# A change to a kernel

A Trainium2 kernel in raw Bass. Each change is traced through the code before it is run; then its result is given, and at the end why.

## The inputs

From the reference program:

~~~python
kernel_name = 'mk_seq_preln_d4_jaxref_r8_6b16f7'
~~~

The reference program's inputs, by name, type and shape:

~~~text
L0_attn_x: float32 [8, 512, 128]
L0_attn_Wq: float32 [128, 128]
L0_attn_Wk: float32 [128, 64]
L0_attn_Wv: float32 [128, 64]
L0_attn_memory: float32 [64, 64]
L0_attn_memory_norm: float32 [64]
L0_attn_memory_weight: float32 [1]
L0_ffn_gate_v: float32 [8, 128]
L0_ffn_gate_g: float32 [8]
L0_ffn_gate_b: float32 [8]
L0_ffn_w1_v: float32 [8, 512, 128]
L0_ffn_w1_g: float32 [8, 512]
L0_ffn_b1: float32 [8, 512]
L0_ffn_w2_v: float32 [8, 128, 512]
L0_ffn_w2_g: float32 [8, 128]
L0_ffn_b2: float32 [8, 128]
L1_attn_qK: float32 [128, 128]
L1_attn_qV: float32 [128, 128]
L1_attn_kK: float32 [128, 128]
L1_attn_kV: float32 [128, 128]
L1_attn_vK: float32 [128, 128]
L1_attn_vV: float32 [128, 128]
L1_attn_pK: float32 [128, 128]
L1_attn_pV: float32 [128, 128]
L1_attn_fK: float32 [512, 128]
L1_attn_fV: float32 [512, 128]
L1_ffn_Wg: float32 [128, 6]
L1_ffn_bg: float32 [6]
L1_ffn_W1: float32 [6, 128, 256]
L1_ffn_b1: float32 [6, 256]
L1_ffn_W2: float32 [6, 256, 128]
L1_ffn_b2: float32 [6, 128]
L2_attn_fw_in_w: float32 [512, 128]
L2_attn_fw_conv_w: float32 [256, 1, 4]
L2_attn_fw_conv_b: float32 [256]
L2_attn_fw_xproj_w: float32 [40, 256]
L2_attn_fw_dt_w: float32 [256, 8]
L2_attn_fw_dt_b: float32 [256]
L2_attn_fw_Alog: float32 [256, 16]
L2_attn_fw_Dp: float32 [256]
L2_attn_fw_out_w: float32 [128, 256]
L2_attn_bw_in_w: float32 [512, 128]
L2_attn_bw_conv_w: float32 [256, 1, 4]
L2_attn_bw_conv_b: float32 [256]
L2_attn_bw_xproj_w: float32 [40, 256]
L2_attn_bw_dt_w: float32 [256, 8]
L2_attn_bw_dt_b: float32 [256]
L2_attn_bw_Alog: float32 [256, 16]
L2_attn_bw_Dp: float32 [256]
L2_attn_bw_out_w: float32 [128, 256]
L2_attn_proj_w: float32 [128, 256]
L2_attn_proj_b: float32 [128]
L2_attn_ln_w: float32 [128]
L2_attn_ln_b: float32 [128]
L2_ffn_gate_W: float32 [128, 8]
L2_ffn_W1: float32 [8, 128, 64]
L2_ffn_b1: float32 [8, 64]
L2_ffn_W2: float32 [8, 64, 128]
L2_ffn_b2: float32 [8, 128]
L2_ffn_Ws1: float32 [128, 64]
L2_ffn_bs1: float32 [64]
L2_ffn_Ws2: float32 [64, 128]
L2_ffn_bs2: float32 [128]
L2_ffn_route_scale: float32 []
L3_attn_Wq: float32 [128, 128]
L3_attn_Wk: float32 [128, 128]
L3_attn_Wv: float32 [128, 128]
L3_ffn_gate_w: float32 [16, 128]
L3_ffn_expert_bias: float32 [16]
L3_ffn_w_gate: float32 [16, 128, 128]
L3_ffn_w_up: float32 [16, 128, 128]
L3_ffn_w_down: float32 [16, 128, 128]
L3_ffn_shared_gate_w: float32 [128, 128]
L3_ffn_shared_up_w: float32 [128, 128]
L3_ffn_shared_down_w: float32 [128, 128]
~~~

## The kernel

This version passes the check below. Parts that the changes do not touch are left out, as marked.

~~~python
from contextlib import ExitStack
import concourse.bass as bass
from concourse import mybir
F32 = mybir.dt.float32
BF16 = mybir.dt.bfloat16
ALU = mybir.AluOpType
ACT = mybir.ActivationFunctionType
AX = mybir.AxisListType
P = 128
NB = 8
L = 512
T = NB * L
NT = T // P
TC = L // P
D = 128
SELW = 32
# ... lines 17 to 20 left out
def chunk(c):
    return bass.ds(c * L, L)
class Chain:
    def __init__(self, eng, sem, base=0):
# ... lines 25 to 29 left out
def alone(eng, S):
    eng.sem_inc(S.passed, 1)
def stage_setup(nc, S, inp, fs):
    pending, clears = S.pending, S.clears
    S.pending, S.clears, S.n_cleared = [], [], len(clears)
    with nc.Block() as block:
# ... lines 36 to 54 left out
        def _(pool):
# ... lines 56 to 59 left out
            nc.gpsimd.affine_select(out=S.ident[:, :], in_=S.ident[:, :], compare_op=ALU.not_equal, fill=1.0,
                                    base=0, pattern=[[-1, P]], channel_multiplier=1).then_inc(S.setup_step, 1)
def build_selectors(nc, S, pool):
    nc.gpsimd.tensor_copy(S.ident_b[:, :], S.ident[:, :])
    nc.gpsimd.memset(S.sel[:, :, :], 0.0).then_inc(S.setup_step, 1)
    for part in range(3):
        pool.wait_ge(S.setup_step, 3 + part)
        nc.gpsimd.affine_select(out=S.sel[:, :, :], in_=S.sel[:, :, :], compare_op=ALU.not_equal, fill=1.0,
                                base=-SELW * part, pattern=[[-1, SELW], [0, P]],
                                channel_multiplier=1).then_inc(S.setup_step, 1)
# ... lines 70 to 73 left out
def layer_norm(nc, S, src, dst, aside=None, affine=None):
    call = S.ln_calls
    S.ln_calls += 1
    pending, clears, primes = S.pending, S.clears, S.primes
    S.pending, S.clears, S.primes = [], [], []
    S.n_cleared += len(clears)
    n_cleared = S.n_cleared
    base = NB * call
    shifted = S.sem(f"ln_shifted{call}") if affine is not None else None
    with ExitStack() as ctx:
        def sb(name, shape, dt=F32):
            return ctx.enter_context(nc.sbuf_tensor(f"ln_{name}{call}", shape, dt))
# ... lines 86 to 100 left out
        def _(pe):
            def means(c):
                pe.wait_ge(S.ln_centered, base + c + 1)
                nc.tensor.matmul(ring[:, c % 4, :], S.mean_w[:, :], src[:, chunk(c)],
                                 start=True, stop=True).then_inc(S.ln_mean, 1)
            def variances(c):
                pe.wait_ge(S.ln_squared, base + c + 1)
# ... lines 108 to 123 left out
            pe.wait_ge(S.ln_centered, base + NB + 4)
            for c in range(NB):
                pe.wait_ge(S.ln_normed, base + c + 1)
# ... lines 127 to 131 left out
        def _(dve):
            for sem, count in primes:
                dve.sem_inc(sem, count)
            for c in range(NB):
                dve.wait_ge(S.ln_mean, base + c + 1)
# ... lines 137 to 159 left out
            for c in range(NB):
                dve.wait_ge(S.ln_spread, base + c + 1)
# ... lines 162 to 171 left out
        def _(act):
            for c in range(NB):
                act.wait_ge(S.ln_centered, base + c + 5)
                act.wait_ge(S.ln_var, base + c + 1)
                nc.scalar.activation(sq[c % 2][:, :], dst[:, chunk(c)], ACT.Square).then_inc(S.ln_squared, 1)
            act.wait_ge(S.ln_var, base + NB + 2)
# ... lines 178 to 180 left out
            if affine is not None:
                gain, offset = affine
                for c in range(NB):
                    act.wait_ge(S.ln_normed, base + c + 5)
# ... lines 185 to 194 left out
def layer_norm_twice(nc, S, src, once, twice):
    call = S.ln_calls
    S.ln_calls += 1
    pending, primes = S.pending, S.primes
    S.pending, S.primes = [], []
    clears, S.clears = S.clears, []
    S.n_cleared += len(clears)
    n_cleared = S.n_cleared
    base = NB * call
    eps_set = S.sem(f"ln2_eps{call}")
    with ExitStack() as ctx:
        def sb(name, shape, dt=F32):
            return ctx.enter_context(nc.sbuf_tensor(f"ln2_{name}{call}", shape, dt))
# ... lines 208 to 224 left out
        def _(pe):
            def means(c):
                pe.wait_ge(S.ln_centered, base + c + 1)
                nc.tensor.matmul(ring[:, c % 4, :], S.mean_w[:, :], src[:, chunk(c)],
                                 start=True, stop=True).then_inc(S.ln_mean, 1)
            def variances(c):
                pe.wait_ge(S.ln_squared, base + c + 1)
# ... lines 232 to 249 left out
            pe.wait_ge(S.ln_centered, base + NB + 4)
            for c in range(NB):
                if c >= 2:
                    pe.wait_ge(S.ln_normed, base + 4 + c - 1)
# ... lines 254 to 259 left out
        def _(dve):
# ... lines 261 to 263 left out
            for c in range(NB):
                dve.wait_ge(S.ln_mean, base + c + 1)
# ... lines 266 to 284 left out
            for c in range(NB):
                dve.wait_ge(S.ln_spread, base + c + 1)
# ... lines 287 to 290 left out
        def _(act):
            for c in range(NB):
                act.wait_ge(S.ln_centered, base + c + 5)
                act.wait_ge(S.ln_var, base + c + 1)
                nc.scalar.activation(sq[c % 2][:, :], once[:, chunk(c)], ACT.Square).then_inc(S.ln_squared, 1)
            act.wait_ge(S.ln_var, base + NB + 2)
# ... lines 297 to 304 left out
def mixture(nc, S, f):
# ... lines 306 to 320 left out
    call = S.ln_calls
    S.ln_calls += 1
    pending, clears, primes = S.pending, S.clears, S.primes
    S.pending, S.clears, S.primes = [], [], []
    S.n_cleared += len(clears)
    n_cleared = S.n_cleared
    base = NB * call
    h = S.h
    with ExitStack() as ctx:
        def sb(name, shape, dt=F32):
            return ctx.enter_context(nc.sbuf_tensor(f"{f.name}_{name}", shape, dt))
        def ps(name, shape):
            return ctx.enter_context(nc.psum_tensor(f"{f.name}_{name}", shape, F32))
# ... lines 334 to 373 left out
        def _(pe):
            def means(c):
                pe.wait_ge(S.ln_centered, base + c + 1)
                nc.tensor.matmul(ring[:, c % 4, :], S.mean_w[:, :], S.x[:, chunk(c)],
                                 start=True, stop=True).then_inc(S.ln_mean, 1)
            def variances(c):
                pe.wait_ge(S.ln_squared, base + c + 1)
# ... lines 381 to 388 left out
            def spread_root(c):
                pe.wait_ge(S.ln_normed, base + c + 1)
# ... lines 391 to 411 left out
            pe.wait_ge(S.ln_centered, base + NB + 4)
# ... lines 413 to 430 left out
            for n in range(NB * U + LAG):
                if n < NB * U:
                    c, u = divmod(n, U)
                    unit = f.units[u]
                    if n < HR:
                        pe.wait_ge(S.ln_normed, base + 8 + (2 * n + 2 if gated else n + 1))
# ... lines 437 to 445 left out
                if n >= LAG:
# ... lines 447 to 452 left out
                    nc.tensor.matmul(y[:, :], f.units[u].w2, s[:, (n - LAG) % R, :], start=(u == 0),
                                     stop=(u == U - 1 and f.b2 is None)).then_inc(f.used, 1)
# ... lines 455 to 475 left out
        def _(act):
# ... lines 477 to 487 left out
            for c in range(NB):
                act.wait_ge(S.ln_centered, base + c + 5)
                act.wait_ge(S.ln_var, base + c + 1)
                nc.scalar.activation(sq[c % 2][:, :], h[:, chunk(c)], ACT.Square).then_inc(S.ln_squared, 1)
            act.wait_ge(S.ln_var, base + NB + 2)
# ... lines 493 to 496 left out
            for n in range(NB * U):
# ... lines 498 to 503 left out
                nc.scalar.activation(a[:, n % R, :], hid[:, slot, :], f.func,
                                     bias=unit.bias if unit.bias is not None else 0.0,
                                     scale=unit.scale if unit.scale is not None else 1.0).then_inc(f.activated, 1)
# ... lines 507 to 509 left out
        def _(pool):
# ... lines 511 to 516 left out
            if f.b2 is not None:
                for c in range(NB):
                    pool.wait_ge(f.turned_copied, c + 1)
                    nc.gpsimd.tensor_copy(gates_f[:, chunk(c)], gates_b[:, chunk(c)]).then_inc(f.turned_copied_f, 1)
        @block.vector
        def _(dve):
            step = Chain(dve, f.step, f.prep_steps)
            def normalise(c):
                dve.wait_ge(f.logits_done, c + 1)
                dve.wait_ge(S.ln_spread, base + c + 1)
# ... lines 527 to 601 left out
            def add(c):
# ... lines 603 to 606 left out
                nc.vector.tensor_tensor(S.x[:, chunk(c)], S.x[:, chunk(c)], y[:, :], ALU.add).then_inc(f.added, 1)
            for sem, count in primes:
                dve.sem_inc(sem, count)
            for c in range(NB):
                dve.wait_ge(S.ln_mean, base + c + 1)
# ... lines 612 to 653 left out
H, DH = 16, 8
ROWS = 9 * DH
MAX_AT = 96
MASKED = -1e30
TWO_ONES = 1.0019378662109375
# ... lines 659 to 661 left out
def new_attention(nc, S, name, KVH, causal):
    a = Attention()
    a.name, a.KVH, a.causal = name, KVH, causal
    a.scale = float(DH) ** -0.5
    a.q_rows = nc.dram_tensor(f"{name}_q_rows", (H, 3 * DH, T), BF16).ap()
    a.k_rows = nc.dram_tensor(f"{name}_k_rows", (KVH, 3 * DH, T), BF16).ap()
    a.v = nc.dram_tensor(f"{name}_v_rows", (T, KVH * DH), F32).ap()
# ... lines 669 to 671 left out
def attention_semaphores(S):
    s, sem = State(), S.sem
    s.calls, s.causal = 0, 0
    s.stack = [[sem(f"at_stack{k}{g}") for g in range(4)] for k in range(2)]
    s.v_loaded = [sem("at_v0"), sem("at_v1")]
    s.ready = sem("at_ready")
    s.q_ready = sem("at_q_ready")
    s.k_ready = sem("at_k_ready")
# ... lines 680 to 692 left out
    s.pv_done = sem("at_pv_done")
    s.evacuated = sem("at_evacuated")
    s.pv_stored = [sem("at_pv_s0"), sem("at_pv_s1")]
# ... lines 696 to 701 stand in the diff
    s.calls += 1
    with ExitStack() as ctx:
        def sb(name, shape, dt=F32):
# ... lines 705 to 713 stand in the diff
        max_rest = sb("max_rest", [P, TC, 4])
        max_part = sb("max_part", [P, TC, 4, 4], BF16)
        max_row = [sb(f"max_row{k}", [16, L], BF16) for k in range(2)]
        pv_sb = [sb(f"pv_sb{k}", [P, L]) for k in range(2)]
        if a.causal:
            mask_q = sb("mask_q", [P, P], BF16)
            mask_k = sb("mask_k", [P, P], BF16)
# ... lines 721 to 724 left out
        TURN_AFTER = 4 if a.causal else 6
        if a.causal:
            SPAN = [[(0, 0, L), (L, P, L - P)], [(0, 2 * P, 2 * P), (2 * P, 3 * P, P)]]
        else:
            SPAN = [[(0, 0, L), (L, 0, L)]] * 2
# ... lines 730 to 734 left out
        def width(kp):
            return sum(w for _, _, w in SPAN[kp])
# ... lines 737 to 745 left out
                else:
                    yield w, (b if A else None), w - BEHIND, 0
        nB = call * NB
# ... lines 749 to 771 stand in the diff
                sp.dma_start(a.pv[bass.ds(b, 1), g].rearrange("o p n -> (o p) n"),
                             pv_sb[g % 2][:, :]).then_inc(s.pv_stored[g % 2], 16)
            def load_v(b, k, first=False):
                if not first:
                    sp.wait_ge(s.v_ready, nB + b - 1)
                alone(sp, S)
                sp.dma_start(v_in[k][:, :, :], a.v[chunk(b), :].rearrange("(t p) c -> p t c", p=P)
                             ).then_inc(s.v_loaded[k], 16)
            def body(b, A, B, k):
                first = isinstance(b, int) and b == 0
                last = isinstance(b, int) and b == NB - 1
                if A and not last:
                    for g in range(2):
                        load(b + 1, g, 1 - k, first=first)
                    load_v(b + 1, 1 - k, first=first)
                for g in range(1, 4):
                    if B:
                        store(b - 1, g)
                    if A and not last and g < 3:
# ... lines 791 to 799 stand in the diff
            sp.wait_ge(s.zeroed, 64 * call + 64)
            body(0, True, False, 0)
            for b in range(1, NB):
                body(b, True, True, b % 2)
            body(NB, False, True, 0)
            for k in range(2):
# ... lines 806 to 821 stand in the diff
            pool.wait_ge(s.ready, 2 * call + 2)
            pool.wait_ge(s.max_step, 5 * 4 * nB + call + 1)
            for k in range(2):
                nc.gpsimd.memset(v[k][:, :, :, DH:DH + 1], 1.0).then_inc(s.ones, 1)
            pool.wait_ge(s.ones, 2 * call + 2)
            def split(b, g):
# ... lines 828 to 830 left out
                alone(pool, S)
                chain = Chain(pool, s.max_step, 5 * (4 * (nB + b) + g) + call + 1)
                chain(nc.gpsimd.tensor_scalar(max_rest[:, :, :], most, -1.0, None, ALU.mult))
                alone(pool, S)
                chain(nc.gpsimd.tensor_copy(max_part[:, :, 0, :], max_rest[:, :, :]))
                alone(pool, S)
                chain(nc.gpsimd.tensor_tensor(max_rest[:, :, :], max_rest[:, :, :], max_part[:, :, 0, :], ALU.subtract))
                alone(pool, S)
                chain(nc.gpsimd.tensor_copy(max_part[:, :, 1, :], max_rest[:, :, :]))
                alone(pool, S)
# ... lines 841 to 843 left out
            def body(b, A, B, k):
                if not A:
                    return
                pool.wait_ge(s.v_loaded[k], 16 * ((nB + b) // 2 + 1) if isinstance(b, int)
# ... lines 848 to 850 left out
                alone(pool, S)
                nc.gpsimd.tensor_copy(v[k][:, :, :, 0:DH], v_in[k][:, :, :].rearrange("p t (h d) -> p t h d", d=DH)
                                      ).then_inc(s.v_ready, 1)
                for g in range(4):
                    split(b, g)
                    pool.wait_ge(s.max_copied, 4 * (nB + b) + g + 1)
                    alone(pool, S)
                    nc.gpsimd.dma_start(a.max_rows[k, g], max_row[g % 2][0:12, :]).then_inc(s.max_stored, 16)
                    pool.wait_ge(s.max_stored, 64 * (nB + b) + 16 * g + 16)
                    alone(pool, S)
# ... lines 861 to 864 left out
        def _(pe):
            if a.causal:
                pe.wait_ge(s.step, 4 * s.causal + 4)
            def bank_free(b, at, k):
                p = at - 3 if at != 2 else -4
# ... lines 870 to 875 left out
            def score_tile(b, n, t, k):
                at = slot(4 * n + t)
                bank_free(b, at, k)
                if n % 4 == 0 and t == 0:
                    pe.wait_ge(s.stack[k][n // 4], 192 * ((nB + b) // 2 + 1) if isinstance(b, int)
                               else 96 * nB + 96 * (b - k) + 192)
                w = (t + 1) * P if a.causal else L
                last = nc.tensor.matmul(sc[:, at % 3, 0:w], q[k][0:MAX_AT, n, t * P:(t + 1) * P], kk[k][0:MAX_AT, n // HK, 0:w],
                                        start=True, stop=not a.causal)
# ... lines 885 to 887 left out
            def scores_of_keys(bb, w, j, k):
                g, kp = w // 2, w % 2
# ... lines 890 to 894 left out
                for kt in range(2):
                    col, first, wide = SPAN[kp][kt]
# ... lines 897 to 903 left out
            def products(bb, w, k, kt):
                g, kp = w // 2, w % 2
# ... lines 906 to 911 left out
                col, first, wide = SPAN[kp][kt]
                for j in range(4):
                    last = nc.tensor.matmul(pv[32 * j:32 * j + 32, first:L],
                                                v[k][:, 2 * kp + kt, (4 * g + j) // HK, :],
                                                prob[w % 2][:, j, col:col + wide], start=(kp == 0 and kt == 0),
                                                stop=(kp == 1 and kt == 1), tile_position=(0, 32 * j),
# ... lines 918 to 920 left out
            def turn(b, g, at, reduced):
                pe.wait_ge(s.max_parts, 4 * (nB + b) + g + 1)
                pe.wait_ge(s.maxed, reduced)
                for t in range(TC):
                    last = nc.tensor.matmul(sc[0:16, at % 3, t * P:(t + 1) * P], max_part[:, t, :, :].rearrange("p i h -> p (i h)"),
                                            S.ident_b[:, :], start=True, stop=True)
                last.then_inc(s.max_turned, 1)
            def body(b, A, B, k):
                for w, bb, wb, odd in waves(b, A, B):
                    kb = k ^ odd
                    for j in range(4):
                        if bb is not None:
# ... lines 933 to 943 left out
                        if j % 2 == 1:
# ... lines 945 to 947 left out
                            elif bb is not None:
# ... lines 949 to 951 left out
        def _(act):
            def exps(bb, w):
                kp = w % 2
                act.wait_ge(s.pv_done, (nB + bb) * 8 + w + 1)
                for j in range(4):
                    act.wait_ge(s.st_done, (nB + bb) * 32 + 4 * w + j + 1)
                    nc.scalar.activation(prob[w % 2][:, j, 0:width(kp)], st[:, j % 2, 0:width(kp)], ACT.Exp,
# ... lines 959 to 964 left out
            def body(b, A, B, k):
                for w, bb, wb, odd in waves(b, A, B):
                    if bb is not None:
                        exps(bb, wb)
                        if wb % 2 == 0 and wb > 0:
                            evacuate(bb, wb // 2 - 1)
                    if w == BEHIND and B:
                        evacuate(b - 1, 3)
# ... lines 973 to 981 stand in the diff
                    dve.wait_ge(s.max_stored, 16 * (4 * (nB + b) + g - 1))
                nc.vector.tensor_copy(max_row[g % 2][:, :], sc[0:16, turn_slot((g + 1) % 4) % 3, :]).then_inc(s.max_copied, 1)
            def body(b, A, B, k):
# ... lines 985 to 987 left out
                for n in range(H):
                    for t in range(TC):
                        w = (t + 1) * P if a.causal else L
# ... lines 991 to 999 left out
    if a.causal:
        s.causal += 1
# ... lines 1002 to 1007 left out
def store_parts(sp, dst, c, parts, sem):
    for i in range(3):
        sp.dma_start(dst[:, DH * i:DH * i + DH, chunk(c)], parts[:, i, :]).then_inc(sem, 16)
STORES = 16 * 7
def projection_semaphores(S):
    s, sem = State(), S.sem
    s.calls, s.q_steps = 0, 0
    s.h_copied = sem("pj_h")
    s.projected = sem("pj_projected")
    s.copied = sem("pj_copied")
    s.q_parts, s.k_parts = sem("pj_q_parts"), sem("pj_k_parts")
    s.q_step, s.k_step = sem("pj_q_step"), sem("pj_k_step")
    s.stored = [sem("pj_stored0"), sem("pj_stored1")]
    S.pj = s
    S.setup_primes += [(s.copied, 3), (s.q_parts, 2), (s.k_parts, 2), (s.stored[0], STORES), (s.stored[1], STORES)]
# ... lines 1023 to 1028 stand in the diff
        w = State()
        w.loaded, w.count = S.sem("m0_loaded"), 16 * 8
        w.q, w.kv, w.mem, w.norm = sb("wq", [D, D]), sb("wkv", [D, 2 * KV]), sb("mem", [P, P]), sb("norm", [P, 2])
        S.clears += [w.mem, w.norm]
# ... lines 1033 to 1035 left out
        for g in range(2):
            S.pending += [(w.mem[KV * g:KV * g + KV, KV * g:KV * g + KV], inp["L0_attn_memory"], w.loaded),
                          (w.norm[KV * g:KV * g + KV, g:g + 1],
                           inp["L0_attn_memory_norm"].rearrange("(p o) -> p o", o=1), w.loaded)]
# ... lines 1040 to 1045 stand in the diff
    s.calls += 1
    KV = a.KVH * DH
    opened, expd, rounded, raised, k_rounded = (sem(f"m0_{n}") for n in ("opened", "exp", "q0", "high", "k0"))
    sigma, summed, inverted, widened, spread_inv, retrieved, num_copied, merged = (
        sem(f"m0_{n}") for n in ("sigma", "den", "inverted", "widened", "spread", "num", "num_copied", "merged"))
    step, k_step = sem("m0_step"), sem("m0_k_step")
# ... lines 1052 to 1059 left out
    with ExitStack() as ctx:
        def sb(name, shape, dt=F32):
            return ctx.enter_context(nc.sbuf_tensor(f"p0_{name}", shape, dt))
        def ps(name, shape):
            return ctx.enter_context(nc.psum_tensor(f"p0_{name}", shape, F32))
        qf, kf = [sb(f"q{k}", [P, L]) for k in range(2)], [sb(f"k{k}", [KV, L]) for k in range(2)]
        vf = [sb(f"v{k}", [P, TC, KV]) for k in range(2)]
        qp, kp = [sb(f"qp{k}", [P, 3, L], BF16) for k in range(2)], [sb(f"kp{k}", [KV, 3, L], BF16) for k in range(2)]
# ... lines 1068 to 1081 left out
        def _(sp):
            for c in range(NB):
                k = c % 2
                sp.wait_ge(s.copied, 3 * c + 6)
                sp.dma_start(a.v[chunk(c), :].rearrange("(t p) n -> p t n", p=P), vf[k][:, :, :]
                             ).then_inc(s.stored[k], 16)
                sp.wait_ge(s.q_parts, c + 3)
# ... lines 1089 to 1094 stand in the diff
        def _(pe):
            def project(c):
                pe.wait_ge(s.copied, 3 * c + 1)
                nc.tensor.matmul(q_ps, w.q[:, :], S.h[:, chunk(c)], start=True, stop=True).then_inc(s.projected, 1)
                pe.wait_ge(s.copied, 3 * c + 2)
                nc.tensor.matmul(k_ps, w.kv[:, :], S.h[:, chunk(c)], start=True, stop=True).then_inc(s.projected, 1)
                pe.wait_ge(s.copied, 3 * c + 3)
# ... lines 1102 to 1139 left out
            for c in range(NB):
# ... lines 1141 to 1146 left out
                if c == NB - 1:
                    pe.wait_ge(listed, 1)
                    pe.wait_ge(s.copied, 3 * NB + 3)
# ... lines 1150 to 1154 left out
        def _(act):
# ... lines 1156 to 1168 left out
            for c in range(NB):
                k = c % 2
                act.wait_ge(s.projected, 3 * c + 1)
                act.wait_ge(s.q_parts, c + 1)
                nc.scalar.activation(qf[k][:, :], q_ps, ACT.Copy).then_inc(s.copied, 1)
                act.wait_ge(s.copied, 3 * c + 4)
# ... lines 1175 to 1179 left out
                act.wait_ge(s.stored[k], STORES * (c // 2) + STORES)
                nc.scalar.activation(qp[k][:, 0, :], qf[k][:, :], ACT.Copy).then_inc(rounded, 1)
                nc.scalar.activation(high[k][:, :], qf[k][:, :], ACT.Relu).then_inc(raised, 1)
                act.wait_ge(s.projected, 3 * c + 2)
                act.wait_ge(s.k_parts, c + 1)
                nc.scalar.activation(kf[k][:, :], k_ps[0:KV, :], ACT.Copy).then_inc(s.copied, 1)
                act.wait_ge(s.copied, 3 * c + 5)
                nc.scalar.activation(kp[k][:, 0, :], kf[k][:, :], ACT.Copy).then_inc(k_rounded, 1)
                act.wait_ge(s.projected, 3 * c + 3)
                nc.scalar.activation(vf[k][:, :, :], v_ps[:, :, 0:KV], ACT.Copy).then_inc(s.copied, 1)
# ... lines 1190 to 1198 left out
            act.wait_ge(counted, JOBS)
            nc.scalar.activation(f.norms[:, :], sums[:, :], ACT.Sqrt).then_inc(rooted, 1)
            copy_num(NB - 1)
# ... lines 1202 to 1207 stand in the diff
                pool.wait_ge(s.k_parts, c + 2)
                pool.wait_ge(s.stored[k], STORES * (c // 2) + STORES)
                chain = Chain(pool, k_step, 2 * c)
                chain(nc.gpsimd.tensor_tensor(k_rest[:, :], kf[k][:, :], kp[k][:, 0, :], ALU.subtract))
                chain(nc.gpsimd.tensor_copy(kp[k][:, 1, :], k_rest[:, :]))
                nc.gpsimd.tensor_tensor(kp[k][:, 2, :], k_rest[:, :], kp[k][:, 1, :], ALU.subtract).then_inc(s.k_parts, 1)
        @block.vector
        def _(dve):
            chain = Chain(dve, step)
            def split_q(c):
                k = c % 2
                dve.wait_ge(rounded, c + 1)
                chain(nc.vector.tensor_tensor(q_rest[:, :], qf[k][:, :], qp[k][:, 0, :], ALU.subtract))
                dve.wait_ge(s.stored[k], STORES * (c // 2) + STORES)
                chain(nc.vector.tensor_copy(qp[k][:, 1, :], q_rest[:, :]))
                nc.vector.tensor_tensor(qp[k][:, 2, :], q_rest[:, :], qp[k][:, 1, :], ALU.subtract).then_inc(s.q_parts, 1)
# ... lines 1224 to 1240 left out
            def merge(c):
# ... lines 1242 to 1244 left out
                nc.vector.scalar_tensor_tensor(out=S.x[:, chunk(c)], in0=inv[:, :], scalar=S.w_mem[:, 0:1],
                                               in1=S.x[:, chunk(c)], op0=ALU.mult, op1=ALU.add).then_inc(merged, 1)
# ... lines 1247 to 1275 left out
def combine(nc, S, a, dst, weight=None):
# ... lines 1277 to 1280 left out
    with ExitStack() as ctx:
# ... lines 1282 to 1288 left out
        def _(sp):
            sp.dma_start(den[:, :], rows[:, DH, :]).then_inc(den_loaded, 16)
            for b in range(NB):
                if b >= 4:
                    sp.wait_ge(multiplied, b - 3)
                sp.dma_start(num[:, b % 4, :], rows[H * b:H * b + H, 0:DH, :]).then_inc(num_loaded[b % 4], 16)
        @block.gpsimd
        def _(pool):
# ... lines 1297 to 1299 left out
            nc.gpsimd.affine_select(out=view, in_=view, compare_op=ALU.not_equal, fill=1.0, base=0,
                                    pattern=[[-1, P], [0, DH]], channel_multiplier=1).then_inc(picked, 1)
# ... lines 1302 to 1310 left out
        def _(dve):
            dve.wait_ge(den_loaded, 16)
            nc.vector.reciprocal(den[:, :], den[:, :]).then_inc(inverse, 1)
            for b in range(NB):
# ... lines 1315 to 1317 left out
                if weight is None:
# ... lines 1319 to 1325 left out
def pattention_semaphores(S):
    s, sem = State(), S.sem
    s.calls = s.step_base = 0
# ... lines 1329 to 1337 left out
    s.step = sem("pt_step")
    S.pt = s
    S.setup_primes += [(s.expd, 2), (s.turned, 4), (s.taken, 2), (s.summed, 2), (s.merged, 1)]
def pattention(nc, S, name, src, keys, values, groups, a=None, merge=None):
    s, pj = S.pt, S.pj
    call = s.calls
    s.calls += 1
    nt = sum(groups)
    ng = len(groups)
    first = [sum(groups[:g]) for g in range(ng)]
    scale = float(D) ** -0.5
    c0, t0 = NB * call, NT * call
    if a is not None:
        pc, s0 = NB * pj.calls, 4 * STORES * pj.calls
        pj.calls += 1
    with ExitStack() as ctx:
        def sb(n, shape, dt=F32):
            return ctx.enter_context(nc.sbuf_tensor(f"{name}_{n}", shape, dt))
        def ps(n, shape):
            return ctx.enter_context(nc.psum_tensor(f"{name}_{n}", shape, F32))
# ... lines 1358 to 1362 left out
        if a is not None:
            qf, kf, vf = ([sb(f"{n}f{k}", [P, L]) for k in range(2)] for n in "qkv")
            qp, kp = ([sb(f"{n}p{k}", [P, 3, L], BF16) for k in range(2)] for n in "qk")
# ... lines 1366 to 1369 left out
        block = ctx.enter_context(nc.Block())
        def tile(i, u):
            return t0 + 8 * i + u
# ... lines 1373 to 1391 stand in the diff
        def _(pool):
            def copy_h(c):
                if c >= 2:
                    pool.wait_ge(s.scored, t0 + 4 * (c - 2) + 4)
                alone(pool, S)
                nc.gpsimd.tensor_copy(hc[c % 2][:, :], src[:, chunk(c)]).then_inc(s.h_copied, 1)
            def split_k(c):
                k = c % 2
                pool.wait_ge(pj.copied, 3 * (pc + c) + 5)
                pool.wait_ge(pj.stored[k], s0 + STORES * (c // 2) + STORES)
                alone(pool, S)
                chain = Chain(pool, pj.k_step, 3 * c)
                split3(chain, nc.gpsimd, kf[k][:, :], k_rest[:, :], kp[k],
# ... lines 1405 to 1410 stand in the diff
                if a is not None:
                    split_k(c)
        @block.tensor
        def _(pe):
            def project(c, n):
                k = c % 2
                pe.wait_ge(pj.copied, 3 * (pc + c) + n + 1)
                if n < 2:
                    nc.tensor.matmul(outs[n][:, :], values[n], turned[k][:, n, :], start=True, stop=True
                                     ).then_inc(pj.projected, 1)
# ... lines 1421 to 1424 left out
                last.then_inc(pj.projected, 1)
# ... lines 1426 to 1428 left out
            for u in range(NT + 2):
# ... lines 1430 to 1436 left out
                if u >= 2:
# ... lines 1438 to 1444 left out
                    if v % 4 == 3:
# ... lines 1446 to 1448 left out
                        if a is None:
# ... lines 1450 to 1454 left out
                if a is not None and u >= 5 and (u - 5) % 4 < 3:
                    project((u - 5) // 4, (u - 5) % 4)
            if a is not None:
# ... lines 1458 to 1460 left out
        def _(act):
            def take(c, n):
                k = c % 2
                act.wait_ge(pj.projected, 3 * (pc + c) + n + 1)
                if n == 0:
                    act.wait_ge(pj.q_parts, pc + c + 1)
                elif n == 1:
                    act.wait_ge(pj.k_parts, pc + c + 1)
                else:
                    act.wait_ge(pj.stored[k], s0 + STORES * (c // 2) + STORES)
                nc.scalar.activation((qf, kf, vf)[n][k][:, :], outs[n][:, :], ACT.Copy).then_inc(pj.copied, 1)
# ... lines 1472 to 1498 left out
        def _(dve):
# ... lines 1500 to 1506 left out
            def norm(u):
# ... lines 1508 to 1510 left out
                for g in range(ng):
                    p = prob[:, u % 4, first[g]:first[g] + groups[g], :]
# ... lines 1513 to 1517 left out
            def split_q(c, step):
                k = c % 2
                if step == 0:
                    dve.wait_ge(pj.copied, 3 * (pc + c) + 4)
                    dve.wait_ge(pj.stored[k], s0 + STORES * (c // 2) + STORES)
                    nc.vector.tensor_copy(qp[k][:, 0, :], qf[k][:, :]).then_inc(pj.q_step, 1)
                    return
                dve.wait_ge(pj.q_step, pj.q_steps + 3 * c + step)
                if step == 1:
                    nc.vector.tensor_tensor(q_rest[:, :], qf[k][:, :], qp[k][:, 0, :], ALU.subtract).then_inc(pj.q_step, 1)
                elif step == 2:
                    nc.vector.tensor_copy(qp[k][:, 1, :], q_rest[:, :]).then_inc(pj.q_step, 1)
                else:
                    nc.vector.tensor_tensor(qp[k][:, 2, :], q_rest[:, :], qp[k][:, 1, :], ALU.subtract
                                            ).then_inc(pj.q_parts, 1)
            negate(0)
            for u in range(NT):
# ... lines 1535 to 1537 left out
                if a is None and u % 4 == 2 and u > 4:
                    finish(u // 4 - 1)
                if a is not None and u >= 7:
                    split_q((u - 7) // 4, (u - 7) % 4)
            if a is None:
# ... lines 1543 to 1547 left out
def layer1_attention(nc, S, inp):
    a = new_attention(nc, S, "a1", 16, True)
    s = S.pt
    with ExitStack() as ctx:
        def sb(n, shape, dt=F32):
            return ctx.enter_context(nc.sbuf_tensor(f"a1_{n}", shape, dt))
# ... lines 1554 to 1558 left out
                 (values[:, 0, :], inp["L1_attn_qV"]), (values[:, 1, :], inp["L1_attn_kV"]),
                 (values[:, 2, :], inp["L1_attn_vV"]), (pkeys[:, :], inp["a1_pKT"]), (pvalues[:, :], inp["L1_attn_pV"]),
                 (fkeys[:, :], inp["a1_fKT"]), (fvalues[:, :, :], inp["L1_attn_fV"].rearrange("(n p) c -> p n c", p=P))]
# ... lines 1562 to 1569 stand in the diff
        s.merged_base = 0
        pattention(nc, S, "a1p", g, pkeys[:, :], [pvalues[:, :]], [1], merge=merge_inner)
        layer_norm(nc, S, g, S.h)
        def merge_outer(dve, c, y):
            nc.vector.tensor_tensor(g[:, chunk(c)], g[:, chunk(c)], y[:, :], ALU.add).then_inc(s.merged, 1)
            dve.wait_ge(s.merged, s.merged_base + c + 2)
            nc.vector.tensor_tensor(S.x[:, chunk(c)], S.x[:, chunk(c)], g[:, chunk(c)], ALU.add)
# ... lines 1577 to 1581 left out
def layer2_mamba(nc, S, inp):
# ... lines 1583 to 1589 left out
    with ExitStack() as ctx:
        def sb(n, shape, dt=F32):
            return ctx.enter_context(nc.sbuf_tensor(f"a2_{n}", shape, dt))
# ... lines 1593 to 1645 left out
        with ExitStack() as inner:
            def si(n, shape, dt=F32):
                return inner.enter_context(nc.sbuf_tensor(f"a2_{n}", shape, dt))
# ... lines 1649 to 2017 left out
        layer_norm(nc, S, S.h, S.h, affine=(small[:, 1:2], small[:, 2:3]))
MASKED_PROB = 1e-9
def layer3_attention(nc, S, inp):
# ... lines 2021 to 2025 left out
    with ExitStack() as ctx:
        def sb(n, shape, dt=F32):
            return ctx.enter_context(nc.sbuf_tensor(f"a3_{n}", shape, dt))
        wq, wk, wv = sb("wq", [D, D]), sb("wk", [D, D]), sb("wv", [D, D])
        loaded, projected, copied = (sem(f"a3_{n}") for n in ("loaded", "projected", "copied"))
        scored, centred, expd, step, inverted, divided, masked = (
            sem(f"a3_{n}") for n in ("scored", "centred", "expd", "step", "inverted", "divided", "masked"))
        constant, later, used, summed, added = (
            sem(f"a3_{n}") for n in ("constant", "later", "used", "summed", "added"))
# ... lines 2035 to 2057 left out
        def _(pe):
            def project(group):
                at, kind, t = groups.index(group), group[0], int(group[1])
                if at >= 2:
                    pe.wait_ge(copied, at - 1)
# ... lines 2063 to 2075 left out
            def score(n):
                j, i = units[n]
                pe.wait_ge(copied, max(copied_to(f"q{i}"), copied_to(f"k{j}")))
# ... lines 2079 to 2083 left out
            def products(n):
                j, i = units[n]
                if n == 0:
                    pe.wait_ge(copied, len(groups))
# ... lines 2088 to 2142 left out
        def _(act):
            def copy(group):
                at = groups.index(group)
                act.wait_ge(projected, at + 1)
                nc.scalar.activation(tiles[group[0]][:, int(group[1]), :, :], out(at), ACT.Copy).then_inc(copied, 1)
# ... lines 2148 to 2205 left out
        def _(pool):
            def sum_later():
                pool.wait_ge(copied, len(groups))
# ... lines 2209 to 2212 left out
            for n, (j, i) in enumerate(units):
# ... lines 2214 to 2220 left out
                if j == i:
                    pool.wait_ge(divided, n + 1)
                    nc.gpsimd.affine_select(out=attn[:, n % 4, :, :], in_=attn[:, n % 4, :, :], compare_op=ALU.is_ge,
                                            fill=MASKED_PROB, base=0, pattern=[[0, NB], [1, P]],
                                            channel_multiplier=-1).then_inc(masked, 1)
# ... lines 2226 to 2231 left out
def new_mixture(S, name, kind, E, EG, K, func, units, factor=1.0, prep_steps=0):
# ... lines 2233 to 2245 left out
    f.step = sem(f"{name}_step")
# ... lines 2247 to 2260 left out
def load(S, f, dst, src):
    f.n_loads += 1
    S.pending.append((dst, src, f.loaded))
def load_b2(S, f, b2, src, E, shared=None):
# ... lines 2265 to 2305 left out
def mixture_2(S, inp, sb):
    E, H = 8, 64
# ... lines 2308 to 2340 left out
def build(nc, inp, out, stages):
    S = State()
    with ExitStack() as ctx:
        def sb(name, shape, dt=F32):
            return ctx.enter_context(nc.sbuf_tensor(name, shape, dt))
# ... lines 2346 to 2350 left out
        S.sem = sem
        S.pending, S.clears, S.primes, S.setup_primes = [], [], [], []
        S.ln_calls = 0
        S.x = sb("x", [D, T])
        S.h = sb("h", [D, T])
        S.ones, S.mean_w, S.eps = sb("ones", [P, P]), sb("mean_w", [P, P]), sb("eps", [P, 1])
        S.ident, S.ident_b = sb("ident", [P, P]), sb("ident_b", [P, P], BF16)
        S.sel, S.sel_pair = sb("sel", [96, SELW, P], BF16), sb("sel_pair", [96, 4, P], BF16)
        S.x_loaded, S.setup_step, S.cleared = sem("x_loaded"), sem("setup_step"), sem("cleared")
        S.stored, S.passed = sem("stored"), sem("passed")
        S.ln_mean, S.ln_centered, S.ln_squared, S.ln_var = (sem(f"ln_{n}") for n in ("mean", "centered", "squared", "var"))
        S.ln_std, S.ln_rstd, S.ln_rows, S.ln_spread = (sem(f"ln_{n}") for n in ("std", "rstd", "rows", "spread"))
        S.ln_normed, S.ln_step, S.ln_turned, S.ln_split = (sem(f"ln_{n}") for n in ("normed", "step", "turned", "split"))
        n_lasting = len(handles)
        first = ExitStack()
        def sb_first(name, shape, dt=F32):
            return first.enter_context(nc.sbuf_tensor(name, shape, dt))
# ... lines 2368 to 2371 left out
        S.w_mem, S.w_dot = sb("w_mem", [P, 1]), sb("w_dot", [P, 1])
# ... lines 2373 to 2382 left out
        def sb_middle(name, shape, dt=F32):
            return middle.enter_context(nc.sbuf_tensor(name, shape, dt))
# ... lines 2385 to 2397 left out
        def sb_last(name, shape, dt=F32):
            return last.enter_context(nc.sbuf_tensor(name, shape, dt))
# ... lines 2400 to 2475 left out
~~~

## The check

Each version is built for the chip and then run in the instruction-level simulator with its race detector on. The run must end, and the outputs must be finite and agree with the reference within bounds. A version can fail by a data race, a semaphore race, a deadlock, NaN or inf, wrong values, a read of memory that it has not written, or a refusal by the build. The simulator fills memory that was never written with NaN and refuses most reads of bytes that still belong to an earlier tile.

## Change 1, to the kernel above

~~~diff
--- before.py
+++ after.py
@@ -696,6 +696,37 @@
     s.step = sem("at_step")
     S.at = s
     S.setup_primes += [(s.maxed, 3), (s.exp_done, 2), (s.pv_done, 2), (s.evacuated, 2)]
+def first_buffers(nc, S, a, ctx):
+    a.q = ctx.enter_context(nc.sbuf_tensor(f"{a.name}_q0", [P, H, L], BF16))
+    a.k = ctx.enter_context(nc.sbuf_tensor(f"{a.name}_k0", [P, a.KVH, L], BF16))
+    a.v_in = ctx.enter_context(nc.sbuf_tensor(f"{a.name}_v_in0", [P, TC, a.KVH * DH], F32))
+def clear_first(S, pool, a):
+    s, n = S.at, a.KVH // 4
+    for g in range(4):
+        pool.memset(a.q[:, 4 * g:4 * g + 4, :].bitcast(F32), 0.0).then_inc(s.q_ready, 1)
+        pool.wait_ge(s.q_ready, 4 * s.calls + g + 1)
+        pool.memset(a.k[64:P, n * g:n * g + n, :].bitcast(F32), TWO_ONES).then_inc(s.k_ready, 1)
+        pool.wait_ge(s.k_ready, 4 * s.calls + g + 1)
+def load_heads(S, sp, a, q, kk, b, g, landed):
+    n = a.KVH // 4
+    for i in range(3):
+        r = 3 * DH * i
+        sp.dma_start(q[r:r + 3 * DH, 4 * g:4 * g + 4, :],
+                     a.q_rows[4 * g:4 * g + 4, :, chunk(b)].rearrange("h r n -> r h n")).then_inc(landed, 16)
+        for j in range(3):
+            sp.dma_start(kk[r + DH * j:r + DH * j + DH, n * g:n * g + n, :],
+                         a.k_rows[n * g:n * g + n, DH * i:DH * i + DH, chunk(b)].rearrange("h r n -> r h n")
+                         ).then_inc(landed, 16)
+def load_first(S, sp, a, c, stored):
+    s = S.at
+    if c == 3:
+        sp.wait_ge(S.pj.stored[0], stored)
+        sp.dma_start(a.v_in[:, :, :], a.v[chunk(0), :].rearrange("(t p) c -> p t c", p=P)).then_inc(s.v_loaded[0], 16)
+    if 3 <= c < 7:
+        g = c - 3
+        sp.wait_ge(s.q_ready, 4 * s.calls + g + 1)
+        sp.wait_ge(s.k_ready, 4 * s.calls + g + 1)
+        load_heads(S, sp, a, a.q, a.k, 0, g, s.stack[0][g])
 def attend(nc, S, a):
     s, KVH, HK = S.at, a.KVH, H // a.KVH
     call = s.calls
@@ -705,9 +736,9 @@
             return ctx.enter_context(nc.sbuf_tensor(f"{a.name}_{name}", shape, dt))
         def ps(name, shape):
             return ctx.enter_context(nc.psum_tensor(f"{a.name}_{name}", shape, F32))
-        q = [sb(f"q{k}", [P, H, L], BF16) for k in range(2)]
-        kk = [sb(f"k{k}", [P, KVH, L], BF16) for k in range(2)]
-        v_in = [sb(f"v_in{k}", [P, TC, KVH * DH]) for k in range(2)]
+        q = [a.q, sb("q1", [P, H, L], BF16)]
+        kk = [a.k, sb("k1", [P, KVH, L], BF16)]
+        v_in = [a.v_in, sb("v_in1", [P, TC, KVH * DH])]
         v = [sb(f"v{k}", [P, TC, KVH, 32]) for k in range(2)]
         prob = [sb(f"prob{k}", [P, 4, 2 * L]) for k in range(2)]
         top = sb("top", [P, TC, H])
@@ -749,23 +780,10 @@
         @block.sync
         def _(sp):
             def load(b, g, k, first=False):
-                if first:
-                    if k == 0:
-                        sp.wait_ge(s.q_ready, 4 * call + g + 1)
-                        sp.wait_ge(s.k_ready, 4 * call + g + 1)
-                else:
+                if not first:
                     sp.wait_ge(s.st_done, (nB + b - 2) * 32 + 8 * g + 8)
                 alone(sp, S)
-                n = 4 // HK
-                for i in range(3):
-                    r = 3 * DH * i
-                    sp.dma_start(q[k][r:r + 3 * DH, 4 * g:4 * g + 4, :],
-                                 a.q_rows[4 * g:4 * g + 4, :, chunk(b)].rearrange("h r n -> r h n")
-                                 ).then_inc(s.stack[k][g], 16)
-                    for j in range(3):
-                        sp.dma_start(kk[k][r + DH * j:r + DH * j + DH, n * g:n * g + n, :],
-                                     a.k_rows[n * g:n * g + n, DH * i:DH * i + DH, chunk(b)].rearrange("h r n -> r h n")
-                                     ).then_inc(s.stack[k][g], 16)
+                load_heads(S, sp, a, q[k], kk[k], b, g, s.stack[k][g])
             def store(b, g):
                 sp.wait_ge(s.evacuated, (nB + b) * 4 + g + 3)
                 alone(sp, S)
@@ -791,9 +809,6 @@
                         load(b + 1, g + 1, 1 - k, first=first)
                 if A:
                     store(b, 0)
-            for g in range(4):
-                load(0, g, 0, first=True)
-            load_v(0, 0, first=True)
             for r in (ROWS, ROWS + 28):
                 sp.dma_start(q[1][r:r + 28, :, :], q[0][P - 28:P, :, :]).then_inc(s.zeroed, 16)
                 sp.dma_start(kk[1][r:r + 28, :, :], kk[0][P - 28:P, :, :]).then_inc(s.zeroed, 16)
@@ -806,16 +821,14 @@
                 sp.wait_ge(s.pv_stored[k], 16 * 2 * (nB + NB))
         @block.gpsimd
         def _(pool):
-            for g in range(4):
-                nc.gpsimd.memset(q[0][:, 4 * g:4 * g + 4, :].bitcast(F32), 0.0).then_inc(s.q_ready, 1)
-                if a.causal and g == 0:
-                    nc.gpsimd.memset(mask_q[:, :], 0.0).then_inc(s.step, 1)
-                    nc.gpsimd.memset(mask_k[:, :], 0.0).then_inc(s.step, 1)
-                    pool.wait_ge(s.step, 4 * s.causal + 2)
-                    nc.gpsimd.affine_select(out=mask_q[:, :], in_=mask_q[:, :], compare_op=ALU.is_ge, fill=MASKED,
-                                            base=0, pattern=[[-1, P]], channel_multiplier=1).then_inc(s.step, 1)
-                    nc.gpsimd.affine_select(out=mask_k[:, :], in_=mask_k[:, :], compare_op=ALU.is_ge, fill=MASKED,
-                                            base=0, pattern=[[1, P]], channel_multiplier=-1).then_inc(s.step, 1)
+            if a.causal:
+                nc.gpsimd.memset(mask_q[:, :], 0.0).then_inc(s.step, 1)
+                nc.gpsimd.memset(mask_k[:, :], 0.0).then_inc(s.step, 1)
+                pool.wait_ge(s.step, 4 * s.causal + 2)
+                nc.gpsimd.affine_select(out=mask_q[:, :], in_=mask_q[:, :], compare_op=ALU.is_ge, fill=MASKED,
+                                        base=0, pattern=[[-1, P]], channel_multiplier=1).then_inc(s.step, 1)
+                nc.gpsimd.affine_select(out=mask_k[:, :], in_=mask_k[:, :], compare_op=ALU.is_ge, fill=MASKED,
+                                        base=0, pattern=[[1, P]], channel_multiplier=-1).then_inc(s.step, 1)
             nc.gpsimd.memset(max_part[:, :, :, :], 0.0).then_inc(s.max_step, 1)
             for k in range(2):
                 nc.gpsimd.memset(v[k][:, :, :, :], 0.0).then_inc(s.ready, 1)
@@ -973,9 +986,6 @@
             steps(act, body)
         @block.vector
         def _(dve):
-            for g in range(4):
-                n = KVH // 4
-                nc.vector.memset(kk[0][64:P, n * g:n * g + n, :].bitcast(F32), TWO_ONES).then_inc(s.k_ready, 1)
             def copy_rows(b, g):
                 dve.wait_ge(s.max_turned, 4 * (nB + b) + g + 1)
                 if not (isinstance(b, int) and b == 0 and call == 0 and g < 2):
@@ -1023,6 +1033,8 @@
 def layer0_attention(nc, S, inp, f):
     a = new_attention(nc, S, "a0", 8, False)
     KV = a.KVH * DH
+    held = ExitStack()
+    first_buffers(nc, S, a, held)
     with ExitStack() as ctx:
         def sb(name, shape, dt=F32):
             return ctx.enter_context(nc.sbuf_tensor(f"p0_{name}", shape, dt))
@@ -1040,6 +1052,7 @@
         layer_norm(nc, S, S.x, S.h)
         layer0_project(nc, S, a, w, f)
     attend(nc, S, a)
+    held.close()
     combine(nc, S, a, S.x, S.w_dot[:, 0:1])
 def layer0_project(nc, S, a, w, f):
     s, sem = S.pj, S.sem
@@ -1089,6 +1102,7 @@
                 store_parts(sp, a.q_rows, c, qp[k], s.stored[k])
                 sp.wait_ge(s.k_parts, c + 3)
                 store_parts(sp, a.k_rows, c, kp[k], s.stored[k])
+                load_first(S, sp, a, c, 2 * STORES)
             for k in range(2):
                 sp.wait_ge(s.stored[k], STORES * (NB // 2 + 1))
         @block.tensor
@@ -1202,6 +1216,7 @@
             widen(NB - 1)
         @block.gpsimd
         def _(pool):
+            clear_first(S, pool, a)
             for c in range(NB):
                 k = c % 2
                 pool.wait_ge(k_rounded, c + 1)
@@ -1373,19 +1388,16 @@
         if a is not None:
             @block.sync
             def _(sp):
-                with sp.Fori(0, NB // 2) as i:
-                    for k in range(2):
-                        c = 2 * i + k
-                        sp.wait_ge(pj.copied, 3 * (pc + c) + 6)
-                        alone(sp, S)
-                        sp.dma_start(a.v[chunk(c), :].rearrange("(t p) n -> p t n", p=P),
-                                     vf[k][:, :].rearrange("p (t n) -> p t n", t=TC)).then_inc(pj.stored[k], 16)
-                        sp.wait_ge(pj.q_parts, pc + c + 3)
-                        alone(sp, S)
-                        store_parts(sp, a.q_rows, c, qp[k], pj.stored[k])
-                        sp.wait_ge(pj.k_parts, pc + c + 3)
-                        alone(sp, S)
-                        store_parts(sp, a.k_rows, c, kp[k], pj.stored[k])
+                for c in range(NB):
+                    k = c % 2
+                    sp.wait_ge(pj.copied, 3 * (pc + c) + 6)
+                    sp.dma_start(a.v[chunk(c), :].rearrange("(t p) n -> p t n", p=P),
+                                 vf[k][:, :].rearrange("p (t n) -> p t n", t=TC)).then_inc(pj.stored[k], 16)
+                    sp.wait_ge(pj.q_parts, pc + c + 3)
+                    store_parts(sp, a.q_rows, c, qp[k], pj.stored[k])
+                    sp.wait_ge(pj.k_parts, pc + c + 3)
+                    store_parts(sp, a.k_rows, c, kp[k], pj.stored[k])
+                    load_first(S, sp, a, c, s0 + 2 * STORES)
                 for k in range(2):
                     sp.wait_ge(pj.stored[k], s0 + STORES * (NB // 2 + 1))
         @block.gpsimd
@@ -1405,6 +1417,8 @@
                        lambda: alone(pool, S)).then_inc(pj.k_parts, 1)
             copy_h(0)
             copy_h(1)
+            if a is not None:
+                clear_first(S, pool, a)
             for c in range(NB):
                 if c + 2 < NB:
                     copy_h(c + 2)
@@ -1562,8 +1576,11 @@
         S.pending = [(dst, src, s.loaded) for dst, src in loads] + S.pending
         s.loaded_count = 16 * len(loads)
         layer_norm_twice(nc, S, S.x, S.h, g)
+        held = ExitStack()
+        first_buffers(nc, S, a, held)
         pattention(nc, S, "a1q", g, keys[:, :], [values[:, n, :] for n in range(3)], [1, 1, 1], a=a)
         attend(nc, S, a)
+        held.close()
         combine(nc, S, a, g)
         def merge_inner(dve, c, y):
             nc.vector.tensor_tensor(g[:, chunk(c)], S.h[:, chunk(c)], y[:, :], ALU.add).then_inc(s.merged, 1)
~~~

### Trace

1. Hunks in order.
 - New `first_buffers`: `a.q`, `a.k`, `a.v_in`, three SBUF tensors.
 - New `clear_first`: pool memsets `a.q` and rows 64:128 of `a.k`, using `q_ready` and `k_ready`.
 - New `load_heads`: 12 DMAs per group. New `load_first`: v at c = 3, groups 0..3 at c = 3..6.
 - `attend`: buffer 0 of q, kk and v_in comes from `a`. `load` loses its first-chunk waits, and the initial `load`/`load_v` calls are gone.
 - `attend`: pool loses the q memsets, and the vector engine loses the `kk[0]` memsets.
 - Layer 0: `held` is opened before `ctx` and closed after `attend`. `load_first` and `clear_first` enter the project block.
 - `pattention`: the sync `Fori` becomes a Python loop with the same stores plus `load_first`; pool gets `clear_first` after two `copy_h`. Layer 1 opens and closes `held`.

2. DMA counts. `load_heads` issues, for each i, one q DMA and three k DMAs: 3 * 4 = 12, and 12 * 16 = 192. PE waits `192 * ((nB + b) // 2 + 1)`, which is 192 for call 0, b = 0. For call 1, nB = 8 gives 960; four earlier k = 0 chunks gave 768, plus 192 is 960. The group width `a.KVH // 4` equals the old `4 // HK`: 2 for KVH = 8 and 4 for KVH = 16. For v, pool waits 16 at call 0 and 80 at call 1; `load_first` adds 16 to `v_loaded[0]` once per call (64 + 16 = 80). The counts agree.

3. Can chunk 0 be read from DRAM before it has landed? The project block waits `S.pj.stored[0] >= 2 * STORES` at c = 3. The prime gives STORES, and chunk 0 issues 1 + 3 + 3 = 7 DMAs, giving 2 * STORES. Chunk 2 increments the same semaphore and is issued before that wait, so could its early increments fill the count? The v store of chunk 2 waits `copied >= 12`, its third copy. ScalarE reaches that copy only after `act.wait_ge(s.stored[k], STORES * (c // 2) + STORES)`, which at c = 2 is 2 * STORES. Its q and k stores come later on the sync queue. So no chunk 2 increment is in flight until chunk 0 is complete. The Trainium skill's DMA page warns of exactly this sharing between DMAs in flight; here the reuse wait closes it.

4. The same in `pattention`: `s0 = 4 * STORES * pj.calls` with `pj.calls` = 1 is 4 * STORES. After layer 0 the value is STORES + 4 * STORES = 5 * STORES, and chunk 0 lifts it to 6 * STORES, the `s0 + 2 * STORES` passed in. Chunk 2's v copy waits in `take` with n = 2 for `s0 + 2 * STORES`, and its store waits for that copy through `copied`. Closed. Groups at c = 4..6 need no further wait, since sync issues them after the satisfied one.

5. Is a load racing a memset? `load_first` waits `q_ready` and `k_ready` at `4 * s.calls + g + 1`. Each group adds one to each. `s.calls` is incremented only in `attend`, after the block in question, so it is 0 in layer 0 and 1 in layer 1: waits 1..4, then 5..8. Pool waits after every memset, so increments stay ordered. The loads write rows 0..71 (24 * 2 + 8 * 2 + 8 = 72), overlapping the k memset in rows 64..71, and that overlap is ordered by `k_ready`.

6. Deadlock? In the project block pool first does eight memsets waiting only on itself; the splits follow. Sync at c = 3 waits for chunk 0 stores and pool memsets, neither dependent on sync's later work. In `pattention` pool runs `copy_h(0)`, `copy_h(1)`, whose c >= 2 wait is not taken, then the memsets. Sync reaches c = 3..6 once; with NB = 8 all four groups are issued. No cycle.

7. Removed waits in `attend`. The copies `q[1][r:r + 28] <- q[0][P - 28:P]` and the kk pair used to follow sync's waits on all four `q_ready`/`k_ready`. Sync now made those waits at c = 3..6 in the earlier block, on the same queue. Rows 100..127 are outside the loads' 0..71, so zeros and TWO_ONES are intact. Loads for b = 1 have `first=True` and formerly took no wait for k = 1, the same as now.

8. Loads and the block end. The project block's final waits are only on `stored`, not on `stack[0][g]` or `v_loaded[0]`. Their destinations are in `held`, which outlives `attend`; PE waits the stack count and pool waits `v_loaded` before the first read. No other tensor takes those bytes meanwhile.

9. DRAM overlap. The loads read columns 0..511 of `q_rows` and `k_rows` while chunks 1 and up store other columns. The ranges interleave but name different elements. Chunk 0 and chunk 1 stores already overlap in time with the same interleaving, so the detector does resolve them by element.

10. Operands. GpSimd memset of `a.k[64:P]` as F32 is an SBUF write of an even number of bf16, with no PSUM. The memory is freshly written before use: q all rows, kk rows 64..127 by memset and 0..71 by load, v_in whole. The mask block keeps the `s.step` order (2 memsets, wait +2, two selects, PE waits +4). `max_step` still starts with a single memset.

11. Lifetimes and space. Layer 0 opens `held` first and closes it after the inner `ctx`; layer 1 nests it after `ln2` tensors are freed. Both are last-in first-out. The extra bytes are 16384 + 8192 + 1024 = 25600 in layer 0 and 16384 + 16384 + 2048 = 34816 in `pattention`. Attend itself holds both copies plus 32 KiB of `prob` and 16 KiB of `v` in layer 1, and it builds. The printed projection tensors (24 KiB of qf/kf/vf/qp/kp) are smaller, but some allocations are left out, so the total cannot be formed.

12. The `Fori` replacement. Integer c gives the same waits: `copied` at 3 * (8 + c) + 6 and so on. Stores alternate k = c % 2 as before. The dropped `alone` calls only increment `passed`; no printed line waits on it.

13. Weighing: the riskiest access is the early DRAM read of chunk 0 under a semaphore shared with chunk 2. It is closed by ScalarE's `stored[k]` wait before the chunk 2 copy. The remaining doubt is SBUF space in `pattention`. The forecast is that the version passes.

Verdict before the run: it passes the check (chance of passing: 83 in 100).

### Result

The version passed the check.

## Why change 1 passed

A near version failed with a data race:

~~~text
RaceCondition: Serialization hazard (Pool instruction with Q7 core 4 writing SBUF partitions 64-79 then Pool instruction with Q7 core 0 writing SBUF partitions 64-79): the earlier instruction is Pool instruction #18 and engine Pool is only synchronized with Pool instructions through #17 when the current instruction issues; two Q7 cores both reading, or both writing, the same 16 SBUF partitions at the same time can corrupt data and hang the Pool engine (seen on trn2 hardware). Make the Pool engine wait for the earlier instruction's completion before it issues the current one.
Earlier instruction:
[cut]
~~~

From that version to this one:

~~~diff
--- before.py
+++ after.py
@@ -701,9 +701,11 @@
     a.k = ctx.enter_context(nc.sbuf_tensor(f"{a.name}_k0", [P, a.KVH, L], BF16))
     a.v_in = ctx.enter_context(nc.sbuf_tensor(f"{a.name}_v_in0", [P, TC, a.KVH * DH], F32))
-def clear_first(nc, S, a):
-    n = a.KVH // 4
+def clear_first(S, pool, a):
+    s, n = S.at, a.KVH // 4
     for g in range(4):
-        nc.gpsimd.memset(a.q[:, 4 * g:4 * g + 4, :].bitcast(F32), 0.0).then_inc(S.at.q_ready, 1)
-        nc.gpsimd.memset(a.k[64:P, n * g:n * g + n, :].bitcast(F32), TWO_ONES).then_inc(S.at.k_ready, 1)
+        pool.memset(a.q[:, 4 * g:4 * g + 4, :].bitcast(F32), 0.0).then_inc(s.q_ready, 1)
+        pool.wait_ge(s.q_ready, 4 * s.calls + g + 1)
+        pool.memset(a.k[64:P, n * g:n * g + n, :].bitcast(F32), TWO_ONES).then_inc(s.k_ready, 1)
+        pool.wait_ge(s.k_ready, 4 * s.calls + g + 1)
 def load_heads(S, sp, a, q, kk, b, g, landed):
     n = a.KVH // 4
@@ -1215,5 +1217,5 @@
         @block.gpsimd
         def _(pool):
-            clear_first(nc, S, a)
+            clear_first(S, pool, a)
             for c in range(NB):
                 k = c % 2
@@ -1417,5 +1419,5 @@
             copy_h(1)
             if a is not None:
-                clear_first(nc, S, a)
+                clear_first(S, pool, a)
             for c in range(NB):
                 if c + 2 < NB:
~~~

The easiest place to break was the pair of Pool memsets in `clear_first`. The memset of `a.q[:, 4 * g:4 * g + 4, :]` starts at partition 0, so Q7 core 4 writes partitions 64-79. The memset of `a.k[64:P, ...]` starts at 64, and cores are counted from the operand's start, so core 0 writes 64-79. The two tensors occupy different bytes, but the rule in the message concerns two cores writing the same 16 partitions at once.

The Trainium skill's GPSIMD page adds that consecutive Pool instructions are not a barrier between cores. `pool.wait_ge(s.q_ready, 4 * s.calls + g + 1)` makes Pool wait for the q memset before it issues the k memset. `pool.wait_ge(s.k_ready, 4 * s.calls + g + 1)` guards the way back: core 0 of the k memset against core 4 of the next group's q memset. With `s.calls` 0 and then 1, the waits are 1..4 and 5..8, one increment per memset.

The near version had the same memsets without these waits. Its message names core 4, then core 0, both writing 64-79, with Pool synchronized only through #17 when the earlier instruction is #18. Core 4 writes 64-79 from an operand that starts at partition 0 and core 0 from one that starts at 64, which fits a q memset followed by a k memset, and the waits after these memsets are all that the passing version adds. The old kernel kept the k memset on `nc.vector`, so no second Pool core wrote there.

On a chip. No chip run of this version is shown, and a pass in the simulator leaves that open.

The trace in hindsight. The forecast was right, but the trace missed the risk that the near version exposed. Step 5 quotes the effect of the deciding lines, "Pool waits after every memset", and credits them only with ordered increments; step 10 checks the `a.k[64:P]` memset without counting cores from partition 64. The q/k core hazard was thus never tested. Step 3 does close the early DRAM read: STORES is 112, and chunk 2 cannot pass 224 before chunk 0 has landed.



Step 11 left the SBUF total open because of left-out allocations; the passing build settles that space suffices. Step 9 inferred the detector's resolution by element; the pass agrees with it for these accesses.

To carry over. When a memset moves to Pool beside another Pool instruction whose operand starts at a different partition, count the Q7 cores from each operand's start, and look for a completion wait between the two wherever different cores write the same 16 partitions, even in different tensors.
